# A change to a kernel

A Trainium2 kernel in raw Bass. Each change is traced through the code before it is run; then its result is given, and at the end why.

## The inputs

The reference program's inputs, by name, type and shape:

~~~text
x: float32 [4, 32, 128, 128]
L0_conv_filters: float32 [24, 2, 15, 15]
L0_conv_w1: float32 [32, 768]
L0_conv_b1: float32 [32]
L1_conv_weight: float32 [32, 32, 5, 5]
L2_conv_w1: float32 [32, 128]
L2_conv_b1: float32 [128]
L2_conv_w2: float32 [128, 288]
L2_conv_b2: float32 [288]
L3_conv_weights1: float32 [32, 32, 16, 16]
~~~

## The kernel

This version passes the check below. Parts that the changes do not touch are left out, as marked.

~~~python
import math
from contextlib import ExitStack
import numpy as np
import concourse.bass as bass
from concourse import mybir
from concourse.alu_op_type import AluOpType as ALU
F32 = mybir.dt.float32
F16 = mybir.dt.float16
ACT = mybir.ActivationFunctionType
AX = mybir.AxisListType
ABSMAX = bass.bass_isa.ReduceOp.absmax
B, C, H, W = 4, 32, 128, 128
P = 128
HR, WR = H // 2, W // 2
NPIX = HR * WR
SO = 24
# ... lines 17 to 19 left out
PADW = WR + 4
ROW = 2 * PADW
PROWS = HR + 7
LEAD = 8
PLANE = 9728
DPL = 16
XPL = 8
QR = 16
QRUN = QR * ROW
NQ = HR // QR
NG = B * NQ
CQ = C // 2
HROWS = QR // 2
LOAD = QRUN + 4
TWIDE = QRUN + 80
YH = HR // 2
# ... lines 36 to 41 stand in the diff
NCH = NPIX // CHUNK
K1 = 9
K2 = 6
TAPS = 9
TILES = {1: [(i, 7) for i in range(0, 63, 7)] + [(63, 2)],
# ... lines 47 to 49 left out
TILES0 = 3
MARKS = 6
AHEAD = 2 * MARKS
X_RE, X_IM, Y_RE, C_HALF, Y_IM, C_ALL = range(1, MARKS + 1)
PRODUCTS = ((0, 0), (0, 1), (1, 0))
FSLOTS = 20
# ... lines 56 to 62 stand in the diff
INVERSE = [(b, n) for n0, n1 in ((0, IBAS), (IBAS, NCH)) for b in range(B) for n in range(n0, n1)]
def build(nc, xt, xn, fw, w1, lw, v1, v2, w3, w3n, const, basis, ibasis, out):
    es = ExitStack()
    with es:
        def sb(name, shape, dt=F32, stack=es):
            return stack.enter_context(nc.sbuf_tensor(name, shape, dt))
        def sem(name):
            return es.enter_context(nc.semaphore(name))
        X = sb("X", [P, B * NPIX])
# ... lines 72 to 80 left out
        red = sb("red", [P, B, 2])
        var = sb("var", [P, B])
        std = sb("std", [P, B])
        rstd = sb("rstd", [P, B])
        shift = sb("shift", [P, B])
        fmax = sb("fmax", [P, SO])
# ... lines 87 to 91 left out
        w1max = sb("w1max", [P, CQ, UNITS])
        frec32 = sb("frec32", [P, 2, C])
        w1col = sb("w1col", [P, 2])
# ... lines 95 to 104 stand in the diff
        mhl = sb("mhl", [P, 2, TILES0, CHUNK], F16, s0)
        patch = sb("patch", [P, 2, 3, TWIDE], F16, s0)
        fws = sb("fws", [P, FSLOTS, C], F32, s0)
        fwx = sb("fwx", [P, 2, WSLOTS, C], F16, s0)
        w1hl = sb("w1hl", [P, CQ, 2, UNITS * C], F16, s0)
        w1x = sb("w1x", [P, 2, UNITS, C], F16, s0)
# ... lines 111 to 113 left out
        PH = sb("PH", [P, 2, 2, PR1, PC1], F16, s1)
# ... lines 115 to 152 left out
        hl_flat = HL[:, :].bitcast(F32)
# ... lines 154 to 159 left out
        py = es.enter_context(nc.psum_tensor("py", [P, 2, CHUNK], F32))
        pn = es.enter_context(nc.psum_tensor("pn", [P, CHUNK], F32))
# ... lines 162 to 166 left out
        c_bank = [pn[:, :], pw[:, :]]
        n0 = CQ * UNITS * C
        norm = wload[:, n0:n0 + BLOCK[0][1] * NWID].rearrange("p (r w) -> p r w", w=NWID)
        pairs = wload[:, n0:n0 + BLOCK[0][1] * NWID].rearrange("p (r w t) -> p r w t", t=2, w=DWID)
# ... lines 171 to 195 stand in the diff
        fcol_read = sem("fcol_read")
        fcol_ready = sem("fcol_ready")
        fw_split = sem("fw_split")
        wmax_ready = sem("wmax_ready")
        wall_ready = sem("wall_ready")
        wrec_ready = sem("wrec_ready")
        w1_hi = sem("w1_hi")
# ... lines 203 to 209 stand in the diff
        staged = sem("staged")
        x_in = [sem(f"x_in{i}") for i in range(2)]
        d_in = [sem(f"d_in{i}") for i in range(2)]
# ... lines 213 to 220 left out
        maghl_done = sem("maghl_done")
        w1x_ready = sem("w1x_ready")
# ... lines 223 to 275 left out
        INJOB = 4
        LASTJOB = INJOB + 2 * B
        def job(k):
# ... lines 279 to 293 stand in the diff
        OUT_AT = {(0, 0): (7, 8, 9, 10), (0, 1): (12, 13, 14, 15), (0, 2): (17, 18, 19, 20),
                  (1, 0): (21, 21, 22, 22), (1, 1): (24, 24, 25, 25), (1, 2): (27, 27, 28, 28)}
        JOBS = [(1, b) for b in range(B)] + [(2, b) for b in range(B)]
        TILES_BEFORE = [sum(len(TILES[layer]) for layer, _ in JOBS[:k]) for k in range(2 * B + 1)]
        def reflect(engine, rows, link):
# ... lines 299 to 303 left out
            for g in range(4):
                q = rows[32 * g:32 * g + 32]
                link(engine.tensor_copy(q[:, :, :, WR + 1], q[:, :, :, WR - g % 2]))
            return engine.tensor_copy(rows[:, :, :, WR + 2], rows[:, :, :, 2])
# ... lines 308 to 324 stand in the diff
                first = LEAD + (YH * yh + r0 + 3 + r - top) * ROW + (3 if kind == 1 else 0) - early
                if kind == 0:
                    to = bass.AP(planes_x, (b * C + c0) * XPL * PLANE + r * COPIES * PLANE + first,
                                 [[XPL * PLANE, c1 - c0], [PLANE - 1, COPIES], [1, n]])
# ... lines 329 to 349 stand in the diff
                src = bass.AP(planes_x, cp * (2 * XPL * PLANE) + q * QRUN + (b * C * XPL * PLANE + LEAD),
                              [[PLANE, 2 * XPL], [ROW, 8], [1, LOAD]])
                sp.dma_start(patch[:, buf, 2, 0:LOAD], src).then_inc(x_in[buf], 16)
                sp.wait_ge(conv_done, t * MARKS + (b * NQ * CQ * MARKS + C_ALL))
                for img in range(2):
                    src = bass.AP(planes_d, cp * (2 * DPL * PLANE) + q * QRUN + ((b * C + img) * DPL * PLANE + LEAD),
                                  [[PLANE, DPL], [ROW, 8], [1, LOAD]])
                    sp.dma_start(patch[:, buf, img, 0:LOAD], src).then_inc(d_in[buf], 16)
            def group_patches(b, q):
                with sp.Fori(0, CQ // 2) as i:
                    for buf in range(2):
                        patches(b, q, i * 2 + buf, buf)
            def xn_part(cp):
                half, n = cp // NCH, cp % NCH
                sp.dma_start(xin[half][:, n * CHUNK:(n + 1) * CHUNK],
# ... lines 365 to 407 stand in the diff
                        xn_part(cp)
# ... lines 409 to 418 stand in the diff
                sp.dma_start(xin[b % 2], xn[:, b * NPIX:(b + 1) * NPIX]).then_inc(xn_in[b % 2], 16)
            sp.wait_ge(y_out, NG + 1)
            sp.dma_start(v1s[:, :], v1).then_inc(v_in, 16)
            sp.dma_start(v2s[:, :, :].rearrange("p t m -> p (t m)"), v2).then_inc(v_in, 16)
            sp.wait_ge(x1_done, 2)
            for s in range(4):
                sp.dma_start(bas[:, s, :, :].rearrange("p h n -> p (h n)"), basis[s]).then_inc(bas_in[s], 16)
            for s in range(IBAS):
                sp.dma_start(ibas[s].rearrange("p h m n -> p (h m n)"), ibasis[s]).then_inc(ibas_in[s], 16)
            sp.wait_ge(tile_out, FREE + TILES_BEFORE[2 * B])
            for kt in range(2):
                sp.dma_start(WL[:, kt, 0, :], w3[kt]).then_inc(w3_in, 16)
                sp.dma_start(WL[:, kt, 1, :], w3n[kt]).then_inc(w3_in, 16)
            with sp.Fori(1, TT // 4) as t4:
                for s in range(4):
                    sp.wait_ge(spec_tile, 4 * t4 + (s - 3))
# ... lines 435 to 437 left out
            for i, (b, n) in enumerate(INVERSE):
                sp.wait_ge(inv_out, i + 1)
# ... lines 440 to 443 left out
                sp.dma_start(out[:, cols], X[:, cols]).then_inc(saved, 16)
            sp.wait_ge(saved, 16 * len(INVERSE))
        @block.gpsimd
        def _(gp):
            steps = [0]
            def link(ins):
                steps[0] += 1
# ... lines 451 to 461 stand in the diff
                return n * i // parts, n * (i + 1) // parts
            def stage(b, block):
                r0, r1 = BLOCK[block]
# ... lines 465 to 476 stand in the diff
                    later = odd if kind == 1 else odd[:, :, 1:DWID]
                    hi, lo = area(kind, 0, block, width), area(kind, 1, block, width)
                    for i in range(count(kind, 0)):
                        a, z = piece(kind, 0, i)
                        if kind == 0:
                            link(nc.gpsimd.tensor_scalar(norm[:, a:z, 1:1 + W], raw[:, a:z, :], rstd[:, b:b + 1],
                                                         shift[:, b:b + 1], ALU.mult, ALU.add))
# ... lines 484 to 490 stand in the diff
                    for i in range(count(kind, 2)):
                        a, z = piece(kind, 2, i)
                        last = nc.gpsimd.tensor_tensor(lo[:, a:z, :], d[:, a:z, :], hi[:, a:z, :], ALU.subtract)
                    last.then_inc(staged, 1)
                    gp.wait_ge(staged, staged_by(b, block, kind))
            stage(0, 1)
# ... lines 497 to 503 stand in the diff
            flat_h = lwh[:, :, :].rearrange("p s m -> p (s m)")
            link(nc.gpsimd.tensor_scalar(wl, wl, wrec[:, 1:2], None, ALU.mult))
            link(nc.gpsimd.tensor_copy(flat_h, wl))
            nc.gpsimd.tensor_tensor(lwl[:, :, :].rearrange("p s m -> p (s m)"), wl, flat_h,
                                    ALU.subtract).then_inc(lw_split, 1)
# ... lines 509 to 511 left out
            gp.wait_ge(norm_ready, 3)
            for b in range(2):
                gp.wait_ge(xn_in[b], 16 * NCH)
                for n in range(NCH):
                    gp.wait_ge(w1x_ready, (NG - 2) * CQ + b * NCH + n + 1)
                    xc = X[:, b * NPIX + n * CHUNK:b * NPIX + (n + 1) * CHUNK]
                    link(nc.gpsimd.tensor_scalar(xc, xc, rstd[:, b:b + 1], shift[:, b:b + 1], ALU.mult, ALU.add))
                    nc.gpsimd.tensor_tensor(xc, xc, xin[b][:, n * CHUNK:(n + 1) * CHUNK], ALU.add).then_inc(x1_part, 1)
            def low_part(k):
                layer, b = JOBS[k]
                s = k % 2
                if k > 0:
                    gp.wait_ge(hi_done, 2 * (k + 1))
                    nc.gpsimd.tensor_tensor(PH[:, s, 1, 1:1 + HR, 1:1 + WR],
                                            t32[:, :].rearrange("p (r w) -> p r w", w=WR),
                                            PH[:, s, 0, 1:1 + HR, 1:1 + WR], ALU.subtract).then_inc(lo_done, 1)
                rows = PH[:, s, :, :, :]
# ... lines 529 to 536 left out
                gp.wait_ge(lo_done, k + 1)
                reflect(nc.gpsimd, rows, link).then_inc(bordered, 1)
            for k in range(2 * B):
                low_part(k)
            gp.wait_ge(w3_in, 64)
# ... lines 542 to 546 left out
            gp.wait_ge(w3max_ready, 1)
            nc.gpsimd.partition_all_reduce(w3all[:, :], w3max[:, :], P, ABSMAX).then_inc(w3all_ready, 1)
            gp.wait_ge(w3rec_ready, 1)
            flat = WW[:, :, :, :, :].rearrange("p k o t i -> p (k o t i)")
            nc.gpsimd.tensor_scalar(flat, flat, w3rec[:, 0:1], 0.5, ALU.mult, ALU.mult).then_inc(ww_ready, 1)
            gp.wait_ge(ww_ready, 1)
            gp.wait_ge(XX_ready, 1)
            for b in range(B):
                nc.gpsimd.tensor_tensor(
                    prod[:, b, :, :], WW[:, 1, :, :, :].rearrange("p o t i -> p o (t i)"),
                    XX[:, 1, b, :, :].rearrange("p t i -> p (t i)").unsqueeze(1).broadcast_to([P, C, 2 * C]),
                    ALU.mult).then_inc(prod_ready, 1)
        @block.scalar
        def _(act):
# ... lines 561 to 563 left out
            root(0, 1)
            act.wait_ge(norm_ready, 1)
            act.wait_ge(zeros_set, 2)
# ... lines 567 to 575 stand in the diff
            def seed(t, ri):
                act.wait_ge(conv_done, t * MARKS + (AHEAD + X_RE + ri))
                nc.scalar.activation(odd_bank[ri], re_bank[ri], ACT.Identity).then_inc(seeded, 1)
            def squares(t):
# ... lines 580 to 583 left out
                nc.scalar.activation(sqi[:, 0, :], re_bank[1], ACT.Square).then_inc(square_done, 1)
                nc.scalar.activation(sqi[:, 1, :], odd_bank[1], ACT.Square).then_inc(square_done, 1)
                act.wait_ge(conv_done, t * MARKS + (AHEAD + C_ALL))
                nc.scalar.activation(sqr[:, 2, :], c_bank[0], ACT.Square).then_inc(c_read, 1)
                nc.scalar.activation(sqi[:, 2, :], c_bank[1], ACT.Square).then_inc(square_done, 1)
            def root_of(t, i):
                act.wait_ge(power_done, t * TILES0 + (i + 1))
                nc.scalar.activation(mag[:, i, :], sqr[:, i, :], ACT.Sqrt).then_inc(mag_done, 1)
            def advance(t):
                root_of(t, 0)
                seed(t + 1, 0)
                root_of(t, 1)
                seed(t + 1, 1)
                root_of(t, 2)
                act.wait_ge(mag_done, t * TILES0 + TILES0)
                squares(t + 1)
            def group_out(g):
                act.wait_ge(staged, staged_by(0, 1, 2))
                act.wait_ge(mixed, g * CQ + (CQ + 1))
                nc.scalar.activation(X[:, bass.ds(g * (2 * CHUNK), 2 * CHUNK)],
                                     py[:, :, :].rearrange("p h n -> p (h n)"), ACT.Identity,
                                     bias=cc("b1"), scale=yscale[:, 0:1]).then_inc(y_out, 1)
# ... lines 606 to 631 left out
            def high_part(k):
# ... lines 633 to 641 left out
                nc.scalar.activation(PH[:, k % 2, 0, 1:1 + HR, 1:1 + WR], xb.rearrange("p (r w) -> p r w", w=WR),
                                     ACT.Identity, bias=shift[:, 0:1], scale=rstd[:, 0:1]).then_inc(hi_done, 1)
                if k:
                    nc.scalar.activation(t32[:, :], xb, ACT.Identity, bias=shift[:, 0:1],
                                         scale=rstd[:, 0:1]).then_inc(hi_done, 1)
            high_part(0)
            root(INJOB, 1)
            act.wait_ge(norm_ready, INJOB + 1)
            for b in range(2, B):
                xb = X[:, b * NPIX:(b + 1) * NPIX]
                nc.scalar.activation(xb, xb, ACT.Identity, bias=shift[:, b:b + 1],
                                     scale=rstd[:, b:b + 1]).then_inc(in_done, 1)
# ... lines 654 to 656 left out
            with act.Fori(0, TT // 2) as t2:
                for s in range(2):
                    act.wait_ge(xT_done, 2 * t2 + (s + 1 + 2))
                    nc.scalar.activation(xT[:, s, :], py16[:, s, :], ACT.Identity).then_inc(xT_out, 1)
        @block.vector
        def _(ve):
            steps = [0]
            def link(ins):
                steps[0] += 1
                ins.then_inc(v_chain, 1)
# ... lines 667 to 674 stand in the diff
                for i in range(n):
                    last = nc.vector.bn_aggr(to[:, i, :],
                                             bst[:, i * NCH:(i + 1) * NCH, :].rearrange("p n s -> p (n s)"))
                link(last)
            def moments_of(mv, n):
                nc.vector.tensor_copy(mom[:, 0:n, 0], mv[:, 0:n, 0])
                link(nc.vector.tensor_tensor(mom[:, 0:n, 1], mv[:, 0:n, 0], mv[:, 0:n, 0], ALU.mult))
                nc.vector.tensor_tensor(mom[:, 0:n, 1], mom[:, 0:n, 1], mv[:, 0:n, 1], ALU.add).then_inc(moments, 1)
            def finish_norm(j, n, done=None, first=0):
# ... lines 684 to 691 left out
                nc.vector.tensor_scalar(var[:, 0:n], var[:, 0:n], 0.0, EPS, ALU.max, ALU.add).then_inc(var_ready, 1)
                ve.wait_ge(std_ready, j + 1)
                link(nc.vector.reciprocal(r, std[:, 0:n]))
                ins = nc.vector.scalar_tensor_tensor(sh, red[:, 0:n, 0], -1.0, r, ALU.mult, ALU.mult)
                if done is None:
# ... lines 697 to 729 stand in the diff
            by_f = [(0, 0, SO, 0), (0, SO, C - SO, 0), (1, 0, 16, 8), (1, 16, 16, 8)]
            for kind, at, n, f0 in by_f:
                last = nc.vector.tensor_copy(frows[0:1, kind, :].rearrange("o (c m) -> o c m", m=C)[:, :, at:at + n],
                                             fall[0:1, f0:f0 + n].unsqueeze(1).broadcast_to([1, 4, n]))
# ... lines 734 to 747 left out
            nc.vector.tensor_tensor(fwx[:, 1, 12:14, :], fws[:, 18:20, :], fwx[:, 0, 12:14, :],
                                    ALU.subtract).then_inc(fw_split, 1)
# ... lines 750 to 753 left out
            link(nc.vector.tensor_reduce(w1max[:, :, :], w1s.rearrange("p q (u m) -> p q u m", m=C), AX.X, ALU.max,
                                         apply_absolute_value=True))
# ... lines 756 to 763 left out
            nc.vector.tensor_scalar(w1col[:, :], fcol[:, :], wrec[:, 0:1], None, ALU.mult).then_inc(wrec_ready, 1)
            def powers(t):
                for i in range(TILES0):
                    ve.wait_ge(square_done, t * TILES0 + (i + 2))
                    nc.vector.tensor_tensor(sqr[:, i, :], sqr[:, i, :], sqi[:, i, :], ALU.add).then_inc(power_done, 1)
            def split(t, i):
                done = t * TILES0 + (i + 1)
                ve.wait_ge(mag_done, done)
                nc.vector.tensor_copy(mhl[:, 0, i, :], mag[:, i, :]).then_inc(mag_hi, 1)
                ve.wait_ge(mag_hi, done)
                ins = nc.vector.tensor_tensor(mhl[:, 1, i, :], mag[:, i, :], mhl[:, 0, i, :], ALU.subtract)
                if i == TILES0 - 1:
                    ins.then_inc(maghl_done, 1)
            def advance(t, cp):
                powers(t)
                ve.wait_ge(mixed, t + 1)
                for i in range(TILES0):
                    split(t, i)
                nc.vector.tensor_copy(w1x[:, :, :, :].rearrange("p h u m -> p (h u m)"),
                                      w1hl[:, bass.ds(cp, 1), :, :].rearrange("p o h n -> p (o h n)")
                                      ).then_inc(w1x_ready, 1)
            def clear_y(g):
                ve.wait_ge(y_out, g + 2)
                nc.vector.memset(py[:, :, :].rearrange("p h n -> p (h n)"), 0.0).then_inc(y_zero, 1)
            def group_stats(g):
                ve.wait_ge(y_out, g + 2)
# ... lines 790 to 806 stand in the diff
                with ve.Fori(g0, g1) as g:
                    advance(g * CQ, g * 0)
# ... lines 809 to 825 stand in the diff
                            advance(g * CQ + cp, cp)
                            ve.wait_ge(x1_part, cp)
                            nc.vector.bn_stats(bst[:, bass.ds(cp - 1, 1), :].rearrange("p o s -> p (o s)"),
                                               X[:, bass.ds(cp * CHUNK - CHUNK, CHUNK)]).then_inc(x1_stat, 1)
                        ve.wait_ge(x1_stat, NCH)
# ... lines 831 to 843 left out
                elif run == 3:
                    ve.wait_ge(group_stat, 2 * (NG - NQ))
# ... lines 846 to 853 left out
            nc.vector.tensor_scalar(t32[:, :], X[:, 0:NPIX], rstd[:, 0:1], shift[:, 0:1],
                                    ALU.mult, ALU.add).then_inc(hi_done, 1)
# ... lines 856 to 893 left out
            def filters(b):
                ve.wait_ge(k_sum, b + 1)
                link(nc.vector.tensor_tensor(k9[:, :], pw[:, 16:16 + TAPS], cc("vb2"), ALU.add))
                scale = kscale[:, b:b + 1]
# ... lines 898 to 914 left out
            def evict(k, i0, i1):
                layer, b = JOBS[k]
                scale = lscale[:, 0:1] if layer == 1 else kscale[:, b:b + 1]
                xb = X[:, b * NPIX:(b + 1) * NPIX].rearrange("p (r w) -> p r w", w=WR)
                for i in range(i0, i1):
                    w0, n = TILES[layer][i]
                    ve.wait_ge(tile_done, TILES_BEFORE[k] + i + 1)
                    parts = [(32 * g, 32, g // 2, g % 2) for g in range(4)] if layer == 1 else \
# ... lines 923 to 936 left out
            def x3_stats(k, i):
                at = JOBS[k][1] * NPIX + i * CHUNK
# ... lines 939 to 971 left out
            nc.vector.tensor_copy(ident16[:, :], cc("ident")).then_inc(ident_ready, 1)
# ... lines 973 to 999 left out
            for sgn in range(2):
                tab = sinw if sgn else cosw
                for g in range(4):
                    for kt in range(2):
                        gk = G[:, kt, :].rearrange("p (b c) -> p b c", b=B)
                        acc = pc[:, 2 * sgn + kt, :].rearrange("p (b g c) -> p b g c", b=B, g=4)
                        if sgn == 0 and g == 0:
                            ins = nc.vector.tensor_scalar(gk, acc[:, :, g, :], tab[:, kt, g:g + 1], None, ALU.mult)
                        else:
                            ins = nc.vector.scalar_tensor_tensor(gk, acc[:, :, g, :], tab[:, kt, g:g + 1], gk,
# ... lines 1010 to 1023 left out
            def mix_modes(b):
# ... lines 1025 to 1040 left out
                parts = LLhl[:, b, :, :, :].rearrange("p h m n -> p h (m n)")
                link(nc.vector.tensor_copy(parts[:, 0, :], flat))
                ins = nc.vector.tensor_tensor(parts[:, 1, :], flat, parts[:, 0, :], ALU.subtract)
                ins.then_inc(LL_ready, 1)
            def add(i):
# ... lines 1046 to 1048 left out
                nc.vector.scalar_tensor_tensor(xc, pc[:, i % 4, :], oscale[:, 0:1], xc,
                                               ALU.mult, ALU.add).then_inc(inv_out, 1)
# ... lines 1051 to 1058 left out
        def _(pe):
            nc.tensor.sem_inc(conv_done, AHEAD)
            nc.tensor.sem_inc(tile_out, FREE)
            nc.tensor.sem_inc(square_done, 1)
            nc.tensor.sem_inc(c_read, 1)
            nc.tensor.sem_inc(y_zero, 1)
            nc.tensor.sem_inc(y_out, 1)
# ... lines 1066 to 1072 stand in the diff
                                           start=True, stop=True)
                ins.then_inc(group_sums, 1)
            pe.wait_ge(const_in, 16)
# ... lines 1076 to 1081 left out
            pe.wait_ge(zeros_set, 2)
# ... lines 1083 to 1085 left out
            def window(buf, k, rt, half, h, col):
                at = half * HROWS * ROW + h * PADW + col
                return patch[64 * rt:64 * rt + 64, buf, k, at:at + HROWS * ROW
                             ].rearrange("p (r w) -> p r w", w=ROW)[:, :, 0:WR]
            def quadrant(bank, half, side):
                at = 64 * half + 32 * side
                return bank[at:at + 32, :]
            def even_pass(buf, ri):
                for kt in range(2):
                    for wt, h in PRODUCTS:
                        first = kt == 0 and wt == h == 0
                        for img in range(2):
                            rows = slice(64 * img, 64 * img + 64)
# ... lines 1099 to 1128 left out
            def mix():
                for part in (((0, 0, 0), (1, 1, 0), (0, 2, 1), (1, 3, 1)), ((2, 2, 2), (2, 3, 3))):
                    for wt, h in PRODUCTS:
                        for half in range(2):
                            rows = slice(64 * half, 64 * half + 64)
# ... lines 1134 to 1138 left out
            def body(g, i, buf):
# ... lines 1140 to 1197 left out
            def tiles(k, first, n):
# ... lines 1199 to 1204 left out
                rows, cols = (7, WR + 1) if layer == 1 else (8, WR)
                at = first % 4
# ... lines 1207 to 1211 left out
            def leftover(k):
                layer = JOBS[k][0]
                for i in range(8, len(TILES[layer])):
                    row, n = TILES[layer][i]
# ... lines 1216 to 1285 left out
            for i, (b, n) in enumerate(INVERSE):
# ... lines 1287 to 1291 left out
                for m in range(4):
                    for wt, h in ((0, 0), (0, 1), (1, 0)):
                        last = nc.tensor.matmul(pc[:, i % 4, :], LLhl[:, b, wt, m, :], ibas[n % IBAS][:, h, m, :],
                                                start=(mm == 0), stop=(mm == 11))
# ... lines 1296 to 1302 stand in the diff
        where[name] = (at, n)
        at += n
    return where, at
CONST_AT, CONST_COLS = _const_columns()
def _shape_constants():
# ... lines 1308 to 1313 stand in the diff
    parts["chan"] = (chan[:, None] == np.arange(C)[None, :]) * 1.0
    parts["one"] = np.ones((P, 1))
    m = np.arange(MODES * MODES)
# ... lines 1317 to 1320 left out
    taps = np.zeros((P, TAPS, K2, 2, 2))
# ... lines 1322 to 1333 left out
        parts[name] = np.array(table).transpose(2, 0, 1).reshape(P, 8)
        parts[name + "w"] = parts[name] / H
    return parts
def _bases():
# ... lines 1338 to 1343 left out
    parts = np.stack([high, (cas - high).astype(np.float16)])
    basis = parts.reshape(2, 4 * P, TT, P).transpose(2, 3, 0, 1).reshape(TT, P, 2 * 4 * P)
    ibasis = parts.reshape(2, 4, P, NCH, CHUNK).transpose(3, 2, 0, 1, 4).reshape(NCH, P, 2 * 4 * CHUNK)
    return np.ascontiguousarray(basis), np.ascontiguousarray(ibasis)
def _phases(v):
# ... lines 1349 to 1355 stand in the diff
    def tap(i, j):
        return f[:, :, j, i].T if 0 <= i < KF and 0 <= j < KF else np.zeros((2, SO), f.dtype)
    for p in range(P):
        t, r, j, i2 = p // 64, p // 32 % 2, p // 8 % 4, p % 8
        row = [2 * i2 + 1 - r - a for a in range(2)]
# ... lines 1361 to 1380 left out
        for cp in range(CQ):
# ... lines 1382 to 1403 left out
def kernel(x, L0_conv_filters, L0_conv_w1, L0_conv_b1, L1_conv_weight, L2_conv_w1, L2_conv_b1, L2_conv_w2,
# ... lines 1405 to 1408 left out
    parts = _shape_constants()
    parts["b1"] = np.tile(np.asarray(L0_conv_b1), 4)[:, None]
    parts["vb1"] = np.asarray(L2_conv_b1)[:, None]
    parts["vb2"] = np.tile(np.asarray(L2_conv_b2).reshape(C, TAPS), (4, 1))
    const = np.zeros((P, CONST_COLS), np.float32)
    for name, (at, n) in CONST_AT.items():
# ... lines 1415 to 1441 left out
~~~

## The check

Each version is built for the chip and then run in the instruction-level simulator with its race detector on. The run must end, and the outputs must be finite and agree with the reference within bounds. A version can fail by a data race, a semaphore race, a deadlock, NaN or inf, wrong values, a read of memory that it has not written, or a refusal by the build. The simulator fills memory that was never written with NaN and refuses most reads of bytes that still belong to an earlier tile.

## Change 1, to the kernel above

~~~diff
--- before.py
+++ after.py
@@ -36,6 +36,7 @@
 BLOCK = ((0, 21), (21, YH))
 ZROWS = 5
 AREA = ZROWS + BLOCK[0][1]
+AREA1 = YH - BLOCK[0][1] + ZROWS
 NWID = W + 2
 DWID = WR + 1
 CHUNK = 512
@@ -56,7 +57,8 @@
 WSLOTS = 14
 UNITS = 4
 COPIES = 4
-EARLY = 8
+HALF = {(1, 0): 0, (0, 1): 1, (1, 1): 2}
+CHUNKS = ((0, 4), (4, 8), (8, 16), (16, 24), (24, 32))
 FREE = 10
 TT = NPIX // P
 IBAS = 4
@@ -95,10 +97,11 @@
         wall = sb("wall", [P, 2])
         wrec = sb("wrec", [P, 2])
         wload = sb("wload", [P, (IBAS - 1) * 4 * CHUNK])
-        HL = sb("HL", [P, (TILES0 * AREA + ZROWS) * ROW + 16], F16)
+        HL = sb("HL", [P, TILES0 * AREA * ROW + 16], F16)
         mv3 = sb("mv3", [P, B, 2])
         zero16 = sb("zero16", [P, P], F16)
         s0 = ExitStack()
+        HL1 = sb("HL1", [P, TILES0 * AREA1 * ROW + 16], F16, s0)
         sqr = sb("sqr", [P, TILES0, CHUNK], F32, s0)
         sqi = sb("sqi", [P, TILES0, CHUNK], F32, s0)
         mag = sb("mag", [P, TILES0, CHUNK], F32, s0)
@@ -171,25 +174,31 @@
         d0 = n0 + BLOCK[0][1] * NWID
         diff = wload[:, d0:d0 + BLOCK[0][1] * DWID].rearrange("p (r w) -> p r w", w=DWID)
         diff1 = mag[:, :, :].rearrange("p t n -> p (t n)")[:, 0:BLOCK[0][1] * WR].rearrange("p (r w) -> p r w", w=WR)
+        even0 = sqi[:, :, :].rearrange("p t n -> p (t n)")[:, 0:BLOCK[0][1] * WR].rearrange("p (r w) -> p r w", w=WR)
         planes_d = nc.dram_tensor("planes_d", [P, DPL, PLANE], F16)
         planes_x = nc.dram_tensor("planes_x", [P, XPL, PLANE], F16)
         def area(kind, h, block, n):
             r0, r1 = BLOCK[block]
-            at = (kind * AREA + ZROWS + (0 if block == 0 else AREA - ZROWS - (r1 - r0))) * ROW
-            return HL[:, at:at + (r1 - r0) * ROW].rearrange("p (r h w) -> p r h w", h=2, w=PADW)[:, :, h, 3:3 + n]
+            if block == 0:
+                buf, at = HL, (kind * AREA + ZROWS) * ROW
+            else:
+                buf, at = HL1, kind * AREA1 * ROW
+            return buf[:, at:at + (r1 - r0) * ROW].rearrange("p (r h w) -> p r h w", h=2, w=PADW)[:, :, h, 3:3 + n]
         def bank(i):
             return pc[:, i % 4, :] if i < 8 else py[:, i - 8, :]
         def cc(name):
             at, n = CONST_AT[name]
             return cst[:, at:at + n]
         const_in = sem("const_in")
-        xt0_in = [sem(f"xt0_in{h}") for h in range(2)]
-        xt_in = sem("xt_in")
+        xt0_in = [sem(f"xt0_in{h}") for h in range(4)]
+        xt_in = [sem(f"xt_in{b}") for b in range(1, B)]
         fw_in = sem("fw_in")
         w1_in = sem("w1_in")
         lw_in = sem("lw_in")
         zeros_set = sem("zeros_set")
-        planes_out = [sem(f"planes_out{kind}") for kind in range(3)]
+        first_out = [sem(f"first_out{i}") for i in range(len(CHUNKS))]
+        half_out = [sem(f"half_out{i}") for i in range(3)]
+        planes_out = [[sem(f"planes_out{block}{kind}") for kind in range(3)] for block in range(2)]
         fmax_ready = sem("fmax_ready")
         fall_ready = sem("fall_ready")
         frow_ready = sem("frow_ready")
@@ -203,7 +212,6 @@
         w1_split = sem("w1_split")
         lw_split = sem("lw_split")
         pads_set = sem("pads_set")
-        first_norm = sem("first_norm")
         first_hi = sem("first_hi")
         first_diff = sem("first_diff")
         first_staged = sem("first_staged")
@@ -279,15 +287,12 @@
             return INJOB - 1 if k == 0 else INJOB + k
         RUNS = [(0, 1), (1, 2), (2, 3), (3, NG - NQ + 1), (NG - NQ + 1, NG - NQ + 2), (NG - NQ + 2, NG - 1), (NG - 1, NG)]
         CONV_RUNS = [(0, 2), (2, NG - NQ + 2), (NG - NQ + 2, NG - 1), (NG - 1, NG)]
-        OUTS = [6] + [4] * (2 * B - 1)
-        def kind_out(n):
-            return 16 * sum(OUTS[:n])
         def staged_by(b, block, kind):
             return 3 * (2 * b + block - 1) + kind + 1
         def first_body(b):
-            return 2 * CQ if b == 1 else (b - 1) * NQ * CQ
+            return (-15, 2 * CQ, NQ * CQ, 2 * NQ * CQ)[b]
         def stride(b):
-            return 1 if b == 1 else 2
+            return 1 if b < 2 else 2
         PIECES = {(0, 0): ((2, 0), (1, 2), (2, 3)), (0, 1): ((2, 5), (1, 7), (2, 8)), (0, 2): ((2, 10), (1, 12), (2, 13)),
                   (1, 0): ((2, 15), (1, 17), (1, 18)), (1, 1): ((1, 19), (1, 20), (1, 21)),
                   (1, 2): ((1, 22), (1, 23), (1, 24))}
@@ -308,17 +313,17 @@
         block = es.enter_context(nc.Block())
         @block.sync
         def _(sp):
-            sp.dma_start(fws[:, :, :].rearrange("p g m -> p (g m)"), fw).then_inc(fw_in, 16)
-            for h in range(2):
-                part = slice(h * NPIX // 2, (h + 1) * NPIX // 2)
+            for h in range(4):
+                part = slice(h * NPIX // 4, (h + 1) * NPIX // 4)
                 sp.dma_start(X[:, part], xt[:, part]).then_inc(xt0_in[h], 16)
             sp.dma_start(cst[:, :], const).then_inc(const_in, 16)
+            sp.dma_start(fws[:, :, :].rearrange("p g m -> p (g m)"), fw).then_inc(fw_in, 16)
             sp.dma_start(wload[:, 0:CQ * UNITS * C], w1).then_inc(w1_in, 16)
-            def plane_out(b, block, kind, r, yh, c0, c1):
+            def plane_out(b, block, kind, r, yh, c0, c1, signal):
                 r0, r1 = BLOCK[block]
                 top = 3 + r if block == 0 and yh == 0 else 0
                 bottom = 4 - r if block == 1 and yh == 1 else 0
-                row = kind * AREA + (ZROWS if block == 0 else AREA - (r1 - r0)) - top
+                buf, row = (HL, kind * AREA + ZROWS - top) if block == 0 else (HL1, kind * AREA1)
                 rows = top + r1 - r0 + bottom
                 early = 3 if top and kind == 1 else 0
                 n = early + rows * ROW + (8 if bottom else 0)
@@ -329,21 +334,23 @@
                 else:
                     to = bass.AP(planes_d, (b * C + c0) * DPL * PLANE + ((kind - 1) * 2 + r) * COPIES * PLANE + first,
                                  [[DPL * PLANE, c1 - c0], [PLANE - 1, COPIES], [1, n]])
-                p0 = 64 * yh + 32 * r
-                src = HL[p0 + c0:p0 + c1, row * ROW - early:row * ROW - early + n]
-                sp.dma_start(to, src.unsqueeze(1).broadcast_to([c1 - c0, COPIES, n])).then_inc(planes_out[kind], 16)
-            def part_out(b, block, i):
-                plane_out(b, block, i // 2 % 3, i % 2, i // 6, 0, C)
-            def all_out(n):
-                for kind in range(3):
-                    sp.wait_ge(planes_out[kind], n)
+                src = buf[4 * c0 + 2 * yh + r:4 * c1:4, row * ROW - early:row * ROW - early + n]
+                sp.dma_start(to, src.unsqueeze(1).broadcast_to([c1 - c0, COPIES, n])).then_inc(signal, 16)
+            def half_planes(i, block, yh):
+                plane_out(0, block, i // 2, i % 2, yh, 0, C, half_out[HALF[block, yh]])
+            def chunk_out(n, i):
+                plane_out(0, 0, i // 2, i % 2, 0, CHUNKS[n][0], CHUNKS[n][1], first_out[n])
+            def all_out(b):
+                for block in range(2):
+                    for kind in range(3):
+                        sp.wait_ge(planes_out[block][kind], 16 * 4 * b)
             def kinds_out(b, body):
                 for (block, kind), at in OUT_AT.items():
                     for i, u in enumerate(at):
                         if body == first_body(b) + stride(b) * u:
                             if i == 0:
                                 sp.wait_ge(staged, staged_by(b, block, kind))
-                            plane_out(b, block, kind, i % 2, i // 2, 0, C)
+                            plane_out(b, block, kind, i % 2, i // 2, 0, C, planes_out[block][kind])
             def patches(b, q, cp, buf):
                 t = q * CQ + cp
                 sp.wait_ge(conv_done, t * MARKS + (b * NQ * CQ * MARKS + X_IM))
@@ -365,43 +372,47 @@
                              xn[:, half * NPIX + n * CHUNK:half * NPIX + (n + 1) * CHUNK]).then_inc(xn_in[half], 16)
             def later_input(n):
                 sp.dma_start(X[:, NPIX + n * CHUNK:NPIX + (n + 1) * CHUNK],
-                             xt[:, NPIX + n * CHUNK:NPIX + (n + 1) * CHUNK]).then_inc(xt_in, 16)
+                             xt[:, NPIX + n * CHUNK:NPIX + (n + 1) * CHUNK]).then_inc(xt_in[n // NCH], 16)
             sp.wait_ge(zeros_set, 2)
-            for kind in range(3):
-                sp.wait_ge(first_staged, kind + 1)
-                for r in range(2):
-                    plane_out(0, 0, kind, r, 0, 0, EARLY)
-            all_out(16 * 2)
-            for cp in range(2):
-                patches(0, 0, cp, cp)
-            for kind in range(3):
-                for r in range(2):
-                    plane_out(0, 0, kind, r, 0, EARLY, C)
-            for cp in range(2, CQ):
-                if cp == 4:
-                    all_out(16 * 4)
-                patches(0, 0, cp, cp % 2)
-                if 4 <= cp < 10:
-                    part_out(0, 0, 6 + cp - 4)
-                if cp >= 4:
-                    later_input(2 * (cp - 4))
-                    later_input(2 * (cp - 4) + 1)
-                if cp == 13:
-                    sp.wait_ge(staged, staged_by(0, 1, 2))
-                if cp >= 13:
-                    part_out(0, 1, 2 * (cp - 13))
-                    part_out(0, 1, 2 * (cp - 13) + 1)
-            all_out(16 * (6 + 2))
-            for cp in range(CQ):
-                patches(0, 1, cp, cp % 2)
-                if cp < 6:
-                    part_out(0, 1, 6 + cp)
-                if cp == 8:
+            for i in range(6):
+                if i % 2 == 0:
+                    sp.wait_ge(first_staged, i // 2 + 1)
+                chunk_out(0, i)
+            sp.wait_ge(first_out[0], 16 * 6)
+            patches(0, 0, 0, 0)
+            for i in range(6):
+                chunk_out(1, i)
+            patches(0, 0, 1, 1)
+            READY = {2: first_out[1], 4: first_out[2], 8: first_out[3], 12: first_out[4], 16: half_out[0]}
+            for n in range(2, 2 * CQ):
+                if n in READY:
+                    sp.wait_ge(READY[n], 16 * 6)
+                patches(0, n // CQ, n % CQ, n % 2)
+                if 2 <= n < 4:
+                    for i in range(3 * (n - 2), 3 * (n - 1)):
+                        chunk_out(2, i)
+                elif 4 <= n < 10:
+                    for i in range(2):
+                        chunk_out(3 + (n - 4) // 3, (n - 4) % 3 * 2 + i)
+                elif 10 <= n < 16:
+                    if n % 2 == 0:
+                        sp.wait_ge(staged, staged_by(0, 1, (n - 10) // 2))
+                    half_planes(n - 10, 1, 0)
+                elif n < 18:
+                    half_planes(n - 16, 0, 1)
+                elif 26 <= n < 30:
+                    half_planes(n - 24, 0, 1)
+                if 10 <= n < 18:
+                    later_input(n - 10)
+                elif 18 <= n < 26:
+                    later_input(NCH + 2 * (n - 18))
+                    later_input(NCH + 2 * (n - 18) + 1)
+                if n == CQ + 8:
                     sp.wait_ge(w1_split, 1)
                     sp.dma_start(wload[:, 0:K1 * P], lw).then_inc(lw_in, 16)
             for b in range(B):
                 if b == B - 1:
-                    all_out(kind_out(2 * B))
+                    all_out(b)
                     sp.wait_ge(lw_split, 1)
                     for cp in range(CQ):
                         patches(b, 0, cp, cp % 2)
@@ -409,10 +420,15 @@
                     for q in range(1, NQ):
                         group_patches(b, q)
                     continue
-                all_out(kind_out(2 * b + 2))
-                for q in range(2 if b == 0 else 0, NQ):
+                if b:
+                    all_out(b)
+                for q in range(0 if b else 2, NQ):
                     for cp in range(CQ):
+                        if b == 0 and cp == 0:
+                            sp.wait_ge(half_out[q - 1], 16 * 6)
                         patches(b, q, cp, cp % 2)
+                        if b == 0 and q == 2 and cp < 6:
+                            half_planes(cp, 1, 1)
                         kinds_out(b + 1, (b * NQ + q) * CQ + cp)
             for b in range(2, B):
                 sp.wait_ge(x1_part, NCH * (b - 1))
@@ -451,11 +467,15 @@
                 ins.then_inc(p_chain, 1)
                 gp.wait_ge(p_chain, steps[0])
             nc.gpsimd.memset(zero16[:, :], 0.0).then_inc(zeros_set, 1)
+            nc.gpsimd.memset(norm[:, :, 0], 0.0)
+            nc.gpsimd.memset(norm[:, :, W + 1], 0.0)
+            rows1 = HL1[:, 0:TILES0 * AREA1 * ROW].rearrange("p (r h w) -> p r h w", h=2, w=PADW)
+            link(nc.gpsimd.memset(rows1[:, :, :, 0:3], 0.0))
+            link(nc.gpsimd.memset(rows1[:, :, :, 3 + WR], 0.0))
+            link(nc.gpsimd.memset(HL1[:, 0:TILES0 * AREA1 * ROW].bitcast(F32).rearrange("p (k n) -> p k n", k=TILES0)
+                                  [:, :, (AREA1 - ZROWS) * ROW // 2:], 0.0))
             gp.wait_ge(fmax_ready, 1)
             nc.gpsimd.partition_all_reduce(fall[:, :], fmax[:, :], P, ABSMAX).then_inc(fall_ready, 1)
-            gp.wait_ge(first_norm, 1)
-            nc.gpsimd.tensor_tensor(diff1, pairs[:, :, 1:DWID, 0], pairs[:, :, 0:WR, 1],
-                                    ALU.subtract).then_inc(first_diff, 1)
             gp.wait_ge(wmax_ready, 1)
             nc.gpsimd.partition_all_reduce(wall[:, 0:1], wmax[:, 0:1], P, ABSMAX).then_inc(wall_ready, 1)
             def rows(n, parts, i):
@@ -465,12 +485,11 @@
                 n = r1 - r0
                 raw = X[:, b * NPIX + r0 * W:b * NPIX + r1 * W].rearrange("p (r w) -> p r w", w=W)
                 def piece(kind, step, i):
-                    if b:
-                        body = first_body(b) + stride(b) * (PIECES[block, kind][step][1] + i)
-                        gp.wait_ge(w1x_ready, body + 1)
-                    return rows(n, PIECES[block, kind][step][0] if b else 1, i)
+                    body = first_body(b) + stride(b) * (PIECES[block, kind][step][1] + i)
+                    gp.wait_ge(w1x_ready, body + 1)
+                    return rows(n, PIECES[block, kind][step][0], i)
                 def count(kind, step):
-                    return PIECES[block, kind][step][0] if b else 1
+                    return PIECES[block, kind][step][0]
                 even, odd = pairs[:, 0:n, :, 1], pairs[:, 0:n, :, 0]
                 for kind, width in ((0, WR), (1, DWID), (2, WR)):
                     d = even[:, :, 0:WR] if kind == 0 else diff[:, 0:n, 0:width]
@@ -484,7 +503,8 @@
                         else:
                             link(nc.gpsimd.tensor_tensor(d[:, a:z, :], later[:, a:z, :], even[:, a:z, 0:width],
                                                          ALU.subtract))
-                    gp.wait_ge(planes_out[kind], kind_out(2 * b + block))
+                    if b > 1:
+                        gp.wait_ge(planes_out[block][kind], 16 * 4 * (b - 1))
                     for i in range(count(kind, 1)):
                         a, z = piece(kind, 1, i)
                         link(nc.gpsimd.tensor_copy(hi[:, a:z, :], d[:, a:z, :]))
@@ -497,7 +517,11 @@
             gp.wait_ge(wmax_ready, 2)
             nc.gpsimd.partition_all_reduce(wall[:, 1:2], wmax[:, 1:2], P, ABSMAX).then_inc(wall_ready, 1)
             gp.wait_ge(norm_ready, 2)
+            for signal in first_out + [half_out[1]]:
+                gp.wait_ge(signal, 16 * 6)
             stage(1, 0)
+            gp.wait_ge(half_out[0], 16 * 6)
+            gp.wait_ge(half_out[2], 16 * 6)
             stage(1, 1)
             gp.wait_ge(lw_scale, 1)
             wl = wload[:, 0:K1 * P]
@@ -567,9 +591,9 @@
             raw = X[:, 0:BLOCK[0][1] * W].rearrange("p (r w t) -> p r w t", t=2, w=WR)
             nc.scalar.activation(area(0, 0, 0, WR), raw[:, :, :, 0], ACT.Identity, bias=shift[:, 0:1],
                                  scale=rstd[:, 0:1]).then_inc(first_hi, 1)
-            act.wait_ge(first_diff, 2)
-            nc.scalar.activation(area(1, 0, 0, DWID), diff, ACT.Identity).then_inc(first_hi, 1)
-            nc.scalar.activation(area(2, 0, 0, WR), diff1, ACT.Identity).then_inc(first_hi, 1)
+            act.wait_ge(first_diff, 1)
+            nc.scalar.activation(area(1, 0, 0, DWID), diff, ACT.Identity, scale=rstd[:, 0:1]).then_inc(first_hi, 1)
+            nc.scalar.activation(area(2, 0, 0, WR), diff1, ACT.Identity, scale=rstd[:, 0:1]).then_inc(first_hi, 1)
             act.wait_ge(wrec_ready, 1)
             for i, (to, w) in enumerate(zip(by_kind(w1hl[:, :, 0, :]), by_kind(w1s))):
                 nc.scalar.activation(to, w, ACT.Identity, scale=w1col[:, i:i + 1]).then_inc(w1_hi, 1)
@@ -667,8 +691,8 @@
                 ve.wait_ge(v_chain, steps[0])
             def batch_stats(b, loaded=None):
                 for i in range(NCH):
-                    if loaded is not None and i % (NCH // 2) == 0:
-                        ve.wait_ge(loaded[i // (NCH // 2)], 16)
+                    if loaded is not None and i % (NCH // 4) == 0:
+                        ve.wait_ge(loaded[i // (NCH // 4)], 16)
                     last = nc.vector.bn_stats(bst[:, i, :], X[:, b * NPIX + i * CHUNK:b * NPIX + (i + 1) * CHUNK])
                 link(last)
             def aggregate(to, n, bst=bst):
@@ -697,33 +721,33 @@
                     link(ins)
                 else:
                     ins.then_inc(done, 1)
-            nc.vector.memset(hl_flat, 0.0).then_inc(zeros_set, 1)
-            nc.vector.memset(norm[:, :, 0], 0.0)
-            link(nc.vector.memset(norm[:, :, W + 1], 0.0))
-            nc.vector.memset(mhl[:, :, :, :].rearrange("p h t n -> p (h t n)").bitcast(F32), 0.0).then_inc(maghl_done, 1)
-            nc.vector.memset(w1x[:, :, :, :].rearrange("p h u m -> p (h u m)").bitcast(F32), 0.0).then_inc(w1x_ready, 1)
-            ve.wait_ge(fw_in, 16)
-            nc.vector.tensor_reduce(fmax[:, :], fws[:, 0:4, 0:SO].rearrange("p g s -> p s g"), AX.X, ALU.max, apply_absolute_value=True).then_inc(fmax_ready, 1)
+            rows0 = HL[:, 0:TILES0 * AREA * ROW].rearrange("p (r h w) -> p r h w", h=2, w=PADW)
+            link(nc.vector.memset(HL[:, 0:TILES0 * AREA * ROW].bitcast(F32).rearrange("p (k n) -> p k n", k=TILES0)
+                                  [:, :, 0:ZROWS * ROW // 2], 0.0))
+            link(nc.vector.memset(rows0[:, :, :, 0:3], 0.0))
+            nc.vector.memset(rows0[:, :, :, 3 + WR], 0.0).then_inc(zeros_set, 1)
             batch_stats(0, xt0_in)
             aggregate(mv, 1)
             moments_of(mv, 1)
+            raw = X[:, 0:BLOCK[0][1] * W].rearrange("p (r w t) -> p r w t", t=2, w=WR)
+            nc.vector.tensor_tensor(diff[:, :, 1:WR], raw[:, :, 0:WR - 1, 1], raw[:, :, 1:WR, 0], ALU.subtract)
+            nc.vector.tensor_tensor(diff1, raw[:, :, :, 1], raw[:, :, :, 0], ALU.subtract)
+            ve.wait_ge(fw_in, 16)
+            nc.vector.tensor_reduce(fmax[:, :], fws[:, 0:4, 0:SO].rearrange("p g s -> p s g"), AX.X, ALU.max,
+                                    apply_absolute_value=True).then_inc(fmax_ready, 1)
             finish_norm(0, 1, norm_ready)
             ve.wait_ge(norm_ready, 1)
             ve.wait_ge(zeros_set, 2)
-            raw = X[:, 0:BLOCK[0][1] * W].rearrange("p (r w) -> p r w", w=W)
-            nc.vector.tensor_scalar(norm[:, :, 1:1 + W], raw, rstd[:, 0:1], shift[:, 0:1],
-                                    ALU.mult, ALU.add).then_inc(first_norm, 1)
-            ve.wait_ge(first_norm, 1)
-            nc.vector.tensor_tensor(diff, pairs[:, :, :, 0], pairs[:, :, :, 1], ALU.subtract).then_inc(first_diff, 1)
+            nc.vector.tensor_scalar(diff[:, :, 0], raw[:, :, 0, 0], red[:, 0, 0:1], -1.0, ALU.subtract, ALU.mult)
+            nc.vector.tensor_scalar(diff[:, :, WR], raw[:, :, WR - 1, 1], red[:, 0, 0:1], None,
+                                    ALU.subtract).then_inc(first_diff, 1)
+            link(nc.vector.tensor_scalar(even0, raw[:, :, :, 0], rstd[:, 0:1], shift[:, 0:1], ALU.mult, ALU.add))
             ve.wait_ge(first_hi, 1)
-            nc.vector.tensor_tensor(area(0, 1, 0, WR), pairs[:, :, 0:WR, 1], area(0, 0, 0, WR),
-                                    ALU.subtract).then_inc(first_staged, 1)
-            ve.wait_ge(first_diff, 2)
-            ve.wait_ge(first_hi, 2)
-            nc.vector.tensor_tensor(area(1, 1, 0, DWID), diff, area(1, 0, 0, DWID),
-                                    ALU.subtract).then_inc(first_staged, 1)
-            ve.wait_ge(first_hi, 3)
-            nc.vector.tensor_tensor(area(2, 1, 0, WR), diff1, area(2, 0, 0, WR), ALU.subtract).then_inc(first_staged, 1)
+            nc.vector.tensor_tensor(area(0, 1, 0, WR), even0, area(0, 0, 0, WR), ALU.subtract).then_inc(first_staged, 1)
+            for kind, d, width in ((1, diff, DWID), (2, diff1, WR)):
+                ve.wait_ge(first_hi, kind + 1)
+                nc.vector.scalar_tensor_tensor(area(kind, 1, 0, width), d, rstd[:, 0:1], area(kind, 0, 0, width),
+                                               ALU.mult, ALU.subtract).then_inc(first_staged, 1)
             ve.wait_ge(fall_ready, 1)
             link(nc.vector.tensor_scalar(fall[:, :], fall[:, :], TINY, None, ALU.max))
             link(nc.vector.reciprocal(frec[:, :], fall[:, :]))
@@ -790,17 +814,18 @@
                 for i in range(2):
                     nc.vector.bn_stats(bst[:, bass.ds(g * 2 + i, 1), :].rearrange("p o s -> p (o s)"),
                                        X[:, bass.ds(g * (2 * CHUNK) + i * CHUNK, CHUNK)]).then_inc(group_stat, 1)
+            nc.vector.memset(mhl[:, :, :, :].rearrange("p h t n -> p (h t n)").bitcast(F32), 0.0).then_inc(maghl_done, 1)
             ve.wait_ge(wrec_ready, 1)
             for i, (hi, lo, w) in enumerate(zip(by_kind(w1hl[:, :, 0, :]), by_kind(w1hl[:, :, 1, :]), by_kind(w1s))):
                 ve.wait_ge(w1_hi, i + 1)
                 last = nc.vector.scalar_tensor_tensor(lo, w, w1col[:, i:i + 1], hi, ALU.mult, ALU.subtract)
             last.then_inc(w1_split, 1)
+            nc.vector.memset(w1x[:, :, :, :].rearrange("p h u m -> p (h u m)").bitcast(F32), 0.0).then_inc(w1x_ready, 1)
             def x_sums(n):
                 nc.vector.bn_stats(bstx[:, bass.ds(n, 1), :].rearrange("p o s -> p (o s)"),
                                    X[:, bass.ds(n * CHUNK + NPIX, CHUNK)]).then_inc(x_stat, 1)
             with ve.Fori(0, CQ) as cp:
                 advance(cp, cp)
-            ve.wait_ge(xt_in, 16 * (B - 1) * NCH)
             for run, (g0, g1) in enumerate(RUNS):
                 if run == 0:
                     continue
@@ -809,17 +834,21 @@
                     clear_y(g - 1)
                     group_stats(g - 1)
                     if run == 1:
-                        with ve.Fori(1, 13) as cp:
+                        with ve.Fori(1, 2) as cp:
                             advance(g * CQ + cp, cp)
-                            x_sums(cp * 2 - 2)
-                            x_sums(cp * 2 - 1)
+                        for b in range(1, B):
+                            ve.wait_ge(xt_in[b - 1], 16 * NCH)
+                            with ve.Fori(4 * b - 2, 4 * b + 2) as cp:
+                                advance(g * CQ + cp, cp)
+                                x_sums(cp * 2 - 4)
+                                x_sums(cp * 2 - 3)
                         ve.wait_ge(x_stat, (B - 1) * NCH)
                         aggregate(mv, B - 1, bstx)
                         moments_of(mv, B - 1)
                         ve.wait_ge(lw_in, 16)
                         nc.vector.tensor_reduce(wmax[:, 1:2], wload[:, 0:K1 * P], AX.X, ALU.max,
                                                 apply_absolute_value=True).then_inc(wmax_ready, 1)
-                        with ve.Fori(13, CQ) as cp:
+                        with ve.Fori(14, CQ) as cp:
                             advance(g * CQ + cp, cp)
                     elif run == 5:
                         with ve.Fori(1, 1 + NCH) as cp:
@@ -1066,7 +1095,7 @@
             nc.tensor.sem_inc(xT_done, 2)
             def stats(j, n, pooled=False):
                 pe.wait_ge(moments, j + 1)
-                ins = nc.tensor.matmul(pn[:, 0:2 * n], cc("channel" if j in (2, INJOB) else "group"),
+                ins = nc.tensor.matmul(pn[:, 0:2 * n], cc("rows" if j < 2 else "channel" if j in (2, INJOB) else "group"),
                                        mom[:, 0:n, :].rearrange("p n s -> p (n s)"), start=True, stop=True)
                 if pooled:
                     ins = nc.tensor.matmul(pn[:, 2:4], cc("channel"), mom[:, 0:1, :].rearrange("p n s -> p (n s)"),
@@ -1296,7 +1325,7 @@
                         mm += 1
                 last.then_inc(inv_done, 1)
 def _const_columns():
-    widths = [("group", P), ("channel", P), ("ident", P), ("mirror", 4 * P), ("taps", TAPS * 4 * K2), ("chan", C),
+    widths = [("rows", P), ("group", P), ("channel", P), ("ident", P), ("mirror", 4 * P), ("taps", TAPS * 4 * K2), ("chan", C),
               ("cosw", 8), ("sinw", 8), ("cos", 8), ("sin", 8), ("one", 1), ("b1", 1), ("vb1", 1), ("vb2", TAPS)]
     at, where = 0, {}
     for name, n in widths:
@@ -1308,6 +1337,7 @@
     p = np.arange(P)
     chan, ph = p % C, p // C
     parts = {}
+    parts["rows"] = (p[:, None] // 8 == p[None, :] // 8) / 8.0
     parts["group"] = (chan[:, None] // 2 == chan[None, :] // 2) / 8.0
     parts["channel"] = (chan[:, None] == chan[None, :]) / 4.0
     parts["ident"] = np.eye(P)
@@ -1349,7 +1379,7 @@
     v = v.reshape(B, C, HR, 2, WR, 2).transpose(3, 5, 1, 0, 2, 4)
     return np.ascontiguousarray(v).reshape(P, B * NPIX)
 def _row_pairs(v):
-    v = v.reshape(B, C, 2, YH, 2, W).transpose(2, 4, 1, 0, 3, 5)
+    v = v.reshape(B, C, 2, YH, 2, W).transpose(1, 2, 4, 0, 3, 5)
     return np.ascontiguousarray(v).reshape(P, B * NPIX)
 def _filters(f):
     out = np.zeros((P, FSLOTS, 2, C), f.dtype)
~~~

### Trace

1. Hunks in order.
 - Constants: `AREA1` is 32-21+5 = 16. `HALF` and `CHUNKS` replace `EARLY`.
 - Memory: `HL` loses 5 rows; `HL1` is new in `s0`; `even0` is a new view on `sqi`; `area` sends block 1 to `HL1`.
 - Semaphores: `xt0_in` x4, `xt_in` x3, `first_out` x5, `half_out` x3, `planes_out` 2x3. `first_norm` goes, and `OUTS`/`kind_out` go.
 - `first_body(0)` = -15 and `stride(0)` = 1.
 - Sync queue: new load order, `plane_out(..., signal)`, a new source partition stride of 4, a new schedule for image 0.
 - Pool queue: border memsets, no first difference, paced `stage(0,1)`, new waits before `stage(1,·)`.
 - ScalarE: `scale=rstd` on the two differences, wait `first_diff` 1.
 - VectorE: new first staging, moved memsets of `mhl` and `w1x`, `x_sums` regrouped by image.
 - TensorE and host: `rows` matrix, `_row_pairs` transposed.

2. Layout. `transpose(1, 2, 4, 0, 3, 5)` gives partition 4c+2yh+r. `buf[4 * c0 + 2 * yh + r:4 * c1:4` reads exactly those. `rows` averages over p//8, which is two channels with four partitions each, divided by 8. The old `group` averaged channel pairs over four partitions too. The pieces agree.

3. First staging arithmetic. With `pairs`, t=1 at w is x[2w] and t=0 at w is x[2w-1], so kind 1 is x[2w-1]-x[2w] with zero edges. The new inner columns are `raw[w-1,1]-raw[w,0]`; column 0 is (x0-mean)*-1; column 64 is x127-mean. All are then multiplied by `rstd`. Kind 2 is raw 1 minus raw 0. Both equal the normalized values. `diff` ends at 4778+1365 = 6143 of 6144 columns; `even0` and `diff1` use 1344 of 1536.

4. Does anything overwrite `even0` or `diff1` early? `sqi` and `mag` are next written for the first convolution. That needs patches, which need `first_staged`, which VectorE raises after reading both views. The dependence closes it.

5. Borders. Columns 0:3 and 67 of both buffers are cleared, as are the top rows of `HL` and the bottom five rows of each kind in `HL1`. VectorE's last memset raises `zeros_set` to 2, and ScalarE and sync wait for 2. Pool's memsets are followed by `link` before `stage(0, 1)`, and sync reads `HL1` only after `staged`. These bytes have a writer.

6. Could pacing `stage(0,1)` deadlock? Its waits on `w1x_ready` run from 1 (body 0) to 10 (body 9). The moved `w1x` memset gives 1, and each `advance` adds one, so 10 needs advance 8. Sync waits for the third `staged` at n=14, after issuing patches 0 to 14, so bodies 0 to 8 have their input. No cycle.

7. Image 0 chunks. Patch n takes channels 2n and 2n+1. Chunk 0 serves n=0,1; chunk 1 serves n=2,3; chunk 2 (issued at n=2,3) serves 4 to 7; chunk 3 (n=4 to 6) serves 8 to 11; chunk 4 (n=7 to 9) serves 12 to 15. Each is awaited at 16*6 = 96, chunks 1 to 4 through `READY`, so the channel side of q=0 holds.

8. Rows for q=0. `first = LEAD + (YH * yh + r0 + 3 + r - top) * ROW`, so block 0, yh 0 fills plane rows 0 to 23+r. A patch reads `[ROW, 8], [1, LOAD]`, with LOAD = 16 rows plus 4 elements: rows 0 to 22 and four elements of row 23. That is covered.

9. Rows for q=1, n=16. The start is row 16; the eight shifts reach row 16+7+15 = 38, plus four elements of row 39. Block 1, yh 0 covers rows 24+r to 34+r (top and bottom both 0). Rows 35 to 39 for r=0, and 36 to 39 for r=1, belong to block 0, yh 1, which begins at row 32+3+r. What does n=16 wait for? `16: half_out[0]`, and `HALF[(1, 0)]` = 0 is block 1, yh 0 only. The removed line `all_out(16 * (6 + 2))` had counted the six block 0 transfers per kind, yh 1 among them.

10. When is block 0, yh 1 written? `elif n < 18: half_planes(n - 16, 0, 1)` issues kind 0, r=0 and r=1 at n=16 and 17, after `patches` of the same trip; kinds 1 and 2 are issued at n=26 to 29. So at n=16 sync reads rows 35 to 38 of `planes_x` for channels 0 and 1, waits only for `conv_done` of body 14, and then issues a write of those rows for all 32 channels. Nothing waits for `x_in[0]` before that write. The Trainium skill's DMA page says that two DMAs through the same engine are not ordered and that the ordering available is the completion semaphore. So this is an unordered read and write of DRAM.

11. Do those bytes hold anything at the read? No earlier trip writes them, so they are still NaN. `planes_d` rows 35 and up are also read for n=16 to 26 before any write; the writes come at 26 to 29. The data matter: output row 31 needs rows of the lower half. NaN would enter body 16 if the run went on. A patch DMA only copies the bytes; TensorE reaches body 16 after body 15, and by step 10 the write is issued when only body 14 is known finished.

12. q=2 reads rows 32 to 54 and a little of 55; it waits for `half_out[1]`, which supplies 35 to 55. q=3 reads 48 to 70 under `half_out[2]`, issued at q=2, cp 0 to 5. Both are sound.

13. Reuse for image 1. `stage(1, 0)` waits for all of `first_out` and `half_out[1]`; `stage(1, 1)` waits for `half_out[0]` and `half_out[2]`. Later images wait for 64*(b-1) on `planes_out[block][kind]`, four transfers each. Counts agree. `x_sums` covers 0 to 23: cp 2 to 5 give 0 to 7, each image after its own `xt_in` of 128.

14. Weighing. The one fault is q=1 of image 0 loading lower-half plane rows before they are stored. It shows as an unordered DRAM read and write at n=16, and as unwritten (NaN) bytes in the patch. The conflicting store is issued before TensorE consumes the bad patch, so the race detector is expected to report first. A NaN or unwritten-read report is the next most likely form.

Verdict before the run: it fails with a data race (chance of passing: 4 in 100).

### Result

The version produced NaN or inf.

~~~text
NonfiniteError: planes_x has 17804 nan elements, 6.380447247706423%
~~~

## Trying a fix

Steps 9 to 11 found it. The `planes_x` source of one patch has 16 * 8 * 2180 = 279040 elements; at n=16 the unstored tail counts 2 * (5550 + 3352) = 17804. A repair can store block 0, yh 1 earlier and await `half_out[1]`.

~~~diff
--- before.py
+++ after.py
@@ -388,4 +388,6 @@
                 if n in READY:
                     sp.wait_ge(READY[n], 16 * 6)
+                if n == CQ:
+                    sp.wait_ge(half_out[1], 16 * 6)
                 patches(0, n // CQ, n % CQ, n % 2)
                 if 2 <= n < 4:
@@ -396,11 +398,8 @@
                         chunk_out(3 + (n - 4) // 3, (n - 4) % 3 * 2 + i)
                 elif 10 <= n < 16:
+                    half_planes(n - 10, 0, 1)
                     if n % 2 == 0:
                         sp.wait_ge(staged, staged_by(0, 1, (n - 10) // 2))
                     half_planes(n - 10, 1, 0)
-                elif n < 18:
-                    half_planes(n - 16, 0, 1)
-                elif 26 <= n < 30:
-                    half_planes(n - 24, 0, 1)
                 if 10 <= n < 18:
                     later_input(n - 10)
~~~

All six block 0, yh 1 stores now go out at n=10 to 15, and n=16 awaits 96 on both semaphores, so q=1 finds rows 35 to 39 in both plane tensors. Each store is still issued once, their source has been staged since the start, and no q=0 patch reads those rows, so the new wait adds no cycle. What remains is a fault in the later images or in left-out code that the early stop hid. Chance of passing: 85 in 100.

The patched version passed the check.

The pass confirms that storing block 0, yh 1 at n=10 to 15 and awaiting `half_out[1]` at n=16 is enough in the simulator; the patched version was not run on a chip. The patch cures the fault. It gives up the late store of the lower rows: q=1 now waits for all of block 0, yh 1, rows 35 to 55 and beyond by `r`, though it reads no further than row 39. By the printed code the stores could also go out at n=4 to 9; that was not run.

## Why change 1 failed

The rule is that a load from DRAM must wait for the completion of every store whose bytes it reads, shifted rows included, and that where one queue issues both, the store must stand before that wait. That the completion semaphore is what orders two DMAs comes from the Trainium skill's page "DMA: Bandwidth & Descriptors"; the missing wait and the late stores are read from the code; the NaN fill comes from the check's text. Before the change, `all_out(16 * (6 + 2))` stood ahead of the first load of q=1. A run on a chip would go wrong too: the loads would fetch whatever the DRAM held.

The trace in hindsight. Steps 9 to 11 found the cause; step 14 chose the wrong report. It weighed the store against TensorE's use of the patch: "The conflicting store is issued before TensorE consumes the bad patch". Step 11 prepared this with "A patch DMA only copies the bytes". Both assumed that NaN counts only once computed with. The message names `planes_x`, the source of the load. In the printed order that load stands before the store in trip n=16, with a `conv_done` wait between them, so the NaN source could be met before any conflicting store was issued. The check lists "NaN or inf" as a failure of its own, beside a data race.

No run reported the unordered pair of step 10. The patched version removes it as well: all six stores of block 0, yh 1 are issued before n=16 and awaited there, and no q=0 patch reads their rows.

Step 10 is also loose: the `planes_x` load waits for the `X_IM` mark of body 14; only the later `C_ALL` wait covers all the convolution passes of that body. Step 11 stops short: kind 2 is not stored until n=28 and 29.

To carry over. When a staged store to DRAM is split into smaller pieces with their own semaphores, work out the last row that each load reaches, shifts included, and match it to the pieces it waits for. If a load precedes the first store of those rows in program order, expect the NaN at the load before a race with the later store.
